# A change to a kernel

A Trainium2 kernel in raw Bass. Each change is traced through the code before it is run; then its result is given, and at the end why.

## The inputs

The reference program's inputs, by name, type and shape:

~~~text
r_dense_features: float32 [512, 128]
ids: int32 [512, 26]
tbl_0: float32 [12500, 128]
tbl_1: float32 [1000, 128]
tbl_2: float32 [12500, 128]
tbl_3: float32 [1250, 128]
tbl_4: float32 [125000, 128]
tbl_5: float32 [1000, 128]
tbl_6: float32 [1250, 128]
tbl_7: float32 [1000, 128]
tbl_8: float32 [12500, 128]
tbl_9: float32 [1250, 128]
tbl_10: float32 [1250, 128]
tbl_11: float32 [1250, 128]
tbl_12: float32 [1000, 128]
tbl_13: float32 [1250, 128]
tbl_14: float32 [12500, 128]
tbl_15: float32 [1000, 128]
tbl_16: float32 [12500, 128]
tbl_17: float32 [12500, 128]
tbl_18: float32 [1250, 128]
tbl_19: float32 [12500, 128]
tbl_20: float32 [1000, 128]
tbl_21: float32 [1000, 128]
tbl_22: float32 [1000, 128]
tbl_23: float32 [1000, 128]
tbl_24: float32 [1250, 128]
tbl_25: float32 [12500, 128]
W_top1: float32 [607, 512]
b_top1: float32 [512]
W_top2: float32 [512, 256]
b_top2: float32 [256]
W_top3: float32 [256, 1]
~~~

## The kernel

This version passes the check below.

~~~python
from contextlib import ExitStack
import concourse.bass as bass
from concourse import mybir
P = 128
NT = 26
F = NT + 1
BLK = 4
NB = -(-F // BLK)
FP = NB * BLK
D = 128
TB = 128
H1, H2 = 512, 256
N1, N2 = H1 // P, H2 // P
SEL = [1, 5, 7, 12, 15, 20, 21, 22]
NS = len(SEL)
GAT = [f for f in range(NT) if f not in SEL]
RP, RC = 125, 8
NBUF = 3
ACT_ROWS = 2
SLOTS = [1 + f for f in SEL] + [0] + [1 + f for f in GAT]
Q = 4
SQ = TB // Q
HALVES = 2
SH = SQ // HALVES
BLOCKS = [[0, 0, 0, 0, 4, 4, 4],
          [4, 1, 1, 1, 1, 5, 5],
          [5, 5, 2, 2, 2, 2, 6],
          [6, 6, 6, 3, 3, 3, 3]]
assert sorted(sorted((BLOCKS[q][r], r)) for q in range(Q) for r in range(NB)) == \
    [[r, i] for r in range(NB) for i in range(r, NB)]
def block_copies(level):
    copies = []
    for q in range(Q):
        ends = [r + 1 for r in range(NB) if r + 1 == NB or BLOCKS[q][r + 1] != BLOCKS[q][r]][::-1]
        if level < len(ends):
            copies.append((q, BLK * ends[level], BLOCKS[q][ends[level] - 1]))
    return copies
LEVELS = 3
assert block_copies(LEVELS - 1) and not block_copies(LEVELS)
TG = 4
WARM = 12
NX = 1 + len(GAT)
NG = 6
SIZES = [NX // NG + (g < NX % NG) for g in range(NG)]
GROUPS = [(sum(SIZES[:g]), SIZES[g]) for g in range(NG)]
assert max(SIZES) <= TG and NG % 2 == 0
ALU = mybir.AluOpType
ACT = mybir.ActivationFunctionType
F32 = mybir.dt.float32
F32R = mybir.dt.float32r
I32 = mybir.dt.int32
U32 = mybir.dt.uint32
def dlrm_tower(nc, dense, ids, picks, tables, w_dense, w_pairs, w2, w3, b1, b2, out):
    B = dense.shape[0]
    T = B // TB
    with ExitStack() as ctx:
        def sb(name, shape, dt=F32):
            return ctx.enter_context(nc.sbuf_tensor(name, shape, dt))
        def ps(name, shape):
            return ctx.enter_context(nc.psum_tensor(name, shape, F32))
        def sem(name):
            return ctx.enter_context(nc.semaphore(name))
        picks_sb = [sb(f"picks{n}_sb", [P, B], I32) for n in range(NS)]
        table = [sb(f"table{n}", [RP, RC, D]) for n in range(NS)]
        t_hi = [sb(f"t_hi{n}", [RP, RC, D], F32R) for n in range(NBUF)]
        t_lo = [sb(f"t_lo{n}", [RP, RC, D], F32R) for n in range(NBUF)]
        onehot = [sb(f"onehot{n}", [RP, RC, B], F32R) for n in range(NBUF)]
        away = [sb(f"away{n}", [RP, ACT_ROWS, B]) for n in range(2)]
        rows_i = sb("rows_i", [P, RC], I32)
        rows = sb("rows", [P, RC])
        rows_neg = sb("rows_neg", [P, RC])
        picked = sb("picked", [P, NS, B])
        ids_sb = sb("ids_sb", [P, T, NT], I32)
        X = [sb(f"X{i}", [P, NX, D]) for i in range(2)]
        XT = sb("XT", [P, TB, FP])
        denseT = [sb(f"denseT{i}", [P, TB]) for i in range(2)]
        Z = sb("Z", [P, BLK, TB])
        h1 = sb("h1", [P, N1, TB])
        h2 = sb("h2", [P, N2, TB])
        y = sb("y", [1, B])
        w_dense_sb = sb("w_dense_sb", [P, 2, H1])
        wd = sb("wd", [P, H1])
        w_pairs_sb = sb("w_pairs_sb", [P, BLK, H1])
        w2_sb = sb("w2_sb", [P, N1, H2])
        w3_sb = sb("w3_sb", [P, N2])
        b1_sb = sb("b1_sb", [P, N1])
        b2_sb = sb("b2_sb", [P, N2])
        ident = sb("ident", [P, P])
        pT = [ps(f"pT{k}", [P, TG, TB]) for k in range(2)]
        pG = [ps(f"pG{s}", [P, 512]) for s in range(2)]
        p1 = [ps("p1_first", [P, N1 - 1, TB]), ps("p1_last", [P, 1, TB])]
        p2 = [ps(f"p2_{n}", [P, TB]) for n in range(N2)]
        pY = p2[0][0:1, :]
        ids_in = sem("ids_in")
        dense_in = [sem(f"dense_in{i}") for i in range(2)]
        gathered = [[sem(f"gathered{i}_{g}") for g in range(NG)] for i in range(2)]
        picks_in = [sem(f"picks_in{n}") for n in range(NS)]
        table_in = [sem(f"table_in{n}") for n in range(NS)]
        wd_in = sem("wd_in")
        w1_in = sem("w1_in")
        rest_in = sem("rest_in")
        zeroed = sem("zeroed")
        ident_ready = sem("ident_ready")
        rows_made = sem("rows_made")
        rows_ready = sem("rows_ready")
        rows_neg_ready = sem("rows_neg_ready")
        pads_ready = sem("pads_ready")
        wd_ready = sem("wd_ready")
        hi_ready = sem("hi_ready")
        away_ready = sem("away_ready")
        onehot_dve = sem("onehot_dve")
        onehot_act = sem("onehot_act")
        lo_ready = sem("lo_ready")
        picked_done = sem("picked_done")
        picked_ready = sem("picked_ready")
        xt_picked = sem("xt_picked")
        transposed = [sem(f"transposed{k}") for k in range(2)]
        xt_copied = [sem(f"xt_copied{k}") for k in range(2)]
        gram_done = [sem(f"gram_done{s}") for s in range(2)]
        z_dve = sem("z_dve")
        z_act = sem("z_act")
        l1_done = [sem("l1_first_done"), sem("l1_last_done")]
        h1_ready = [sem("h1_first_ready"), sem("h1_last_ready")]
        l2_done = [sem(f"l2_done{n}") for n in range(N2)]
        h2_ready = [sem(f"h2_ready{n}") for n in range(N2)]
        l3_done = sem("l3_done")
        y_ready = sem("y_ready")
        stored = sem("stored")
        def copy_products(copy, s, level, quadrants):
            for j in quadrants:
                src = pG[s][32 * j:32 * j + FP, 0:SH * FP].rearrange("p (b c) -> p c b", c=FP)
                b = j * SQ + s * SH
                for q, end, i in block_copies(level):
                    last = copy(Z[32 * q:32 * q + end, :, b:b + SH], src[0:end, BLK * i:BLK * i + BLK, :])
            return last
        def copy_group(copy, g):
            x, n = GROUPS[g]
            return copy(XT[:, :, NS + x:NS + x + n].rearrange("p b f -> p f b"), pT[g % 2][:, 0:n, :])
        block = ctx.enter_context(nc.Block())
        @block.sync
        def _(sp):
            sp.dma_start(ids_sb[:], ids.rearrange("(t p) f -> p t f", p=TB)).then_inc(ids_in, 16)
            for n in range(NS):
                sp.dma_start(picks_sb[n][:], picks[n, :].partition_broadcast(P)).then_inc(picks_in[n], 16)
                sp.dma_start(table[n][:], tables[SEL[n]].rearrange("(p c) d -> p c d", c=RC)) \
                    .then_inc(table_in[n], 16)
                if n == 1:
                    for par in range(2):
                        sp.dma_start(X[par][:, 0, :], dense[par * TB:(par + 1) * TB, :]).then_inc(dense_in[par], 16)
            sp.dma_start(w_dense_sb[:], w_dense).then_inc(wd_in, 16)
            sp.dma_start(w_pairs_sb[:], w_pairs).then_inc(w1_in, 16)
            sp.dma_start(w2_sb[:], w2).then_inc(rest_in, 16)
            sp.dma_start(w3_sb[:], w3).then_inc(rest_in, 16)
            sp.dma_start(b1_sb[:], b1).then_inc(rest_in, 16)
            sp.dma_start(b2_sb[:], b2).then_inc(rest_in, 16)
            for t in range(2, T):
                sp.wait_ge(transposed[0], NG // 2 * (t - 2) + 1)
                sp.dma_start(X[t % 2][:, 0, :], dense[t * TB:(t + 1) * TB, :]).then_inc(dense_in[t % 2], 16)
            sp.wait_ge(y_ready, T)
            sp.dma_start(out.rearrange("b o -> o b"), y[:]).then_inc(stored, 16)
            sp.wait_ge(stored, 16)
        @block.gpsimd
        def _(pool):
            pool.iota(rows_i[:], [[1, RC]], base=0, channel_multiplier=RC).then_inc(rows_made, 1)
            pool.memset(ident[:], 0.0).then_inc(zeroed, 1)
            pool.wait_ge(zeroed, 1)
            pool.affine_select(out=ident[:], in_=ident[:], compare_op=ALU.not_equal, fill=1.0, base=0,
                               pattern=[[-1, P]], channel_multiplier=1).then_inc(ident_ready, 1)
            pool.wait_ge(ids_in, 16)
            for t in range(T):
                for g, (x0, n) in enumerate(GROUPS):
                    if t >= 2:
                        pool.wait_ge(transposed[g % 2], NG // 2 * (t - 2) + g // 2 + 1)
                    for x in range(max(x0, 1), x0 + n):
                        f = GAT[x - 1]
                        at = ids_sb[:, t, f:f + 1].bitcast(U32)
                        pool.indirect_dma_start(X[t % 2][:, x, :], None, tables[f], bass.IndirectOffsetOnAxis(at, 0)) \
                            .then_inc(gathered[t % 2][g], 16)
        @block.vector
        def _(dve):
            def copy_transposed(t, g):
                dve.wait_ge(transposed[0], NG // 2 * t + g // 2 + 1)
                if g == 0:
                    dve.tensor_copy(denseT[t % 2][:], pT[0][:, 0, :])
                copy_group(dve.tensor_copy, g).then_inc(xt_copied[0], 1)
            def relu_h2(t):
                dve.wait_ge(l2_done[1], t + 1)
                dve.tensor_scalar(h2[:, 1, :], p2[1][:], b2_sb[:, 1:2], 0.0, ALU.add, ALU.max).then_inc(h2_ready[1], 1)
            dve.wait_ge(rows_made, 1)
            dve.tensor_copy(rows[:], rows_i[:]).then_inc(rows_ready, 1)
            dve.memset(XT[:, :, F:FP], 0.0).then_inc(pads_ready, 1)
            dve.memset(Z[:], 0.0).then_inc(pads_ready, 1)
            dve.wait_ge(rows_ready, 1)
            for n in range(NS):
                dve.wait_ge(picks_in[n], 16)
                if n >= NBUF:
                    dve.wait_ge(picked_done, n - NBUF + 1)
                for c in range(ACT_ROWS, RC):
                    last = dve.tensor_scalar(onehot[n % NBUF][:, c, :], picks_sb[n][0:RP, :], rows[0:RP, c:c + 1], None,
                                             ALU.is_equal)
                last.then_inc(onehot_dve, 1)
                dve.wait_ge(hi_ready, n + 1)
                dve.tensor_tensor(t_lo[n % NBUF][:], table[n][:], t_hi[n % NBUF][:].bitcast(F32),
                                  ALU.subtract).then_inc(lo_ready, 1)
            for g in range(0, NG, 2):
                copy_transposed(0, g)
            dve.wait_ge(wd_in, 16)
            dve.tensor_tensor(wd[:], w_dense_sb[:, 0, :], w_dense_sb[:, 1, :], ALU.add).then_inc(wd_ready, 1)
            dve.wait_ge(pads_ready, 2)
            for t in range(T):
                for s in range(HALVES):
                    dve.wait_ge(gram_done[s], t + 1)
                    for level in range(LEVELS):
                        if level >= 1:
                            dve.wait_ge(z_dve, (t * HALVES + s) * LEVELS + level)
                        copy_products(dve.tensor_copy, s, level, (0, 1)).then_inc(z_dve, 1)
                if 1 <= t < T - 1:
                    relu_h2(t - 1)
                if t + 1 < T - 1:
                    for g in range(0, NG, 2):
                        copy_transposed(t + 1, g)
                dve.wait_ge(l1_done[0], t + 1)
                for n in range(N1 - 1):
                    last = dve.tensor_scalar(h1[:, n, :], p1[0][:, n, :], b1_sb[:, n:n + 1], 0.0, ALU.add, ALU.max)
                last.then_inc(h1_ready[0], 1)
                if t == T - 2:
                    copy_transposed(t + 1, 0)
                    relu_h2(t)
                    copy_transposed(t + 1, 2)
                    copy_transposed(t + 1, 4)
            relu_h2(T - 1)
        @block.scalar
        def _(act):
            def copy_transposed(t, g):
                act.wait_ge(transposed[1], NG // 2 * t + g // 2 + 1)
                copy_group(act.copy, g).then_inc(xt_copied[1], 1)
            def copy_picked(t):
                act.copy(XT[:, :, 0:NS].rearrange("p b f -> p f b"), picked[:, :, t * TB:(t + 1) * TB]) \
                    .then_inc(xt_picked, 1)
            def relu_h2(t):
                act.wait_ge(l2_done[0], t + 1)
                act.activation(h2[:, 0, :], p2[0][:], ACT.Relu, bias=b2_sb[:, 0:1]).then_inc(h2_ready[0], 1)
            def copy_y(t):
                act.wait_ge(l3_done, t + 1)
                act.copy(y[:, t * TB:(t + 1) * TB], pY).then_inc(y_ready, 1)
            act.wait_ge(rows_made, 1)
            act.activation(rows_neg[:], rows_i[:], ACT.Copy, scale=-1.0).then_inc(rows_neg_ready, 1)
            act.wait_ge(rows_neg_ready, 1)
            for n in range(NS):
                act.wait_ge(picks_in[n], 16)
                if n >= 2:
                    act.wait_ge(onehot_act, n - 1)
                for c in range(ACT_ROWS):
                    last = act.activation(away[n % 2][:, c, :], picks_sb[n][0:RP, :], ACT.Abs,
                                          bias=rows_neg[0:RP, c:c + 1])
                last.then_inc(away_ready, 1)
                act.wait_ge(table_in[n], 16)
                if n >= NBUF:
                    act.wait_ge(picked_done, n - NBUF + 1)
                act.copy(t_hi[n % NBUF][:], table[n][:]).then_inc(hi_ready, 1)
                act.wait_ge(away_ready, n + 1)
                act.activation(onehot[n % NBUF][:, 0:ACT_ROWS, :], away[n % 2][:], ACT.Relu, bias=1.0, scale=-1.0) \
                    .then_inc(onehot_act, 1)
                if n >= 1:
                    act.wait_ge(picked_done, n)
                    act.copy(picked[:, n - 1, :], pG[(n - 1) % 2][:]).then_inc(picked_ready, 1)
            act.wait_ge(picked_done, NS)
            act.copy(picked[:, NS - 1, :], pG[(NS - 1) % 2][:]).then_inc(picked_ready, 1)
            act.wait_ge(picked_ready, NS)
            copy_picked(0)
            for g in range(1, NG, 2):
                copy_transposed(0, g)
            act.wait_ge(pads_ready, 2)
            act.wait_ge(rest_in, 64)
            for t in range(T):
                for s in range(HALVES):
                    act.wait_ge(gram_done[s], t + 1)
                    for level in range(LEVELS):
                        if level >= 1:
                            act.wait_ge(z_act, (t * HALVES + s) * LEVELS + level)
                        copy_products(act.copy, s, level, (2, 3)).then_inc(z_act, 1)
                if 1 <= t < T - 1:
                    relu_h2(t - 1)
                if t + 1 < T - 1:
                    copy_picked(t + 1)
                    copy_transposed(t + 1, 1)
                if 1 <= t < T - 1:
                    copy_y(t - 1)
                if t + 1 < T - 1:
                    copy_transposed(t + 1, 3)
                    copy_transposed(t + 1, 5)
                act.wait_ge(l1_done[1], t + 1)
                act.activation(h1[:, N1 - 1, :], p1[1][:, 0, :], ACT.Relu, bias=b1_sb[:, N1 - 1:N1]) \
                    .then_inc(h1_ready[1], 1)
                if t == T - 2:
                    copy_picked(t + 1)
                    copy_transposed(t + 1, 1)
                    relu_h2(t)
                    copy_transposed(t + 1, 3)
                    copy_y(t)
                    copy_transposed(t + 1, 5)
            relu_h2(T - 1)
            copy_y(T - 1)
        @block.tensor
        def _(pe):
            def warm_up(n):
                for _ in range(n):
                    pe.matmul(pT[0][:, 0, :], ident[:], ident[:], start=True, stop=True)
            def transpose_group(t, g):
                x, n = GROUPS[g]
                if g == 0:
                    pe.wait_ge(dense_in[t % 2], 16 * (t // 2 + 1))
                pe.wait_ge(gathered[t % 2][g], 16 * (n - (g == 0)) * (t // 2 + 1))
                if NG * t + g >= 2:
                    pe.wait_ge(xt_copied[g % 2], NG // 2 * t + g // 2)
                for f in range(n):
                    last = pe.transpose(pT[g % 2][:, f, :], X[t % 2][:, x + f, :], ident[:])
                last.then_inc(transposed[g % 2], 1)
            def gram(t):
                for k in range(2):
                    pe.wait_ge(xt_copied[k], NG // 2 * (t + 1))
                pe.wait_ge(xt_picked, t + 1)
                if t >= 1:
                    pe.wait_ge(z_dve, HALVES * LEVELS * t)
                    pe.wait_ge(z_act, HALVES * LEVELS * t)
                for s in range(HALVES):
                    for i in range(SH):
                        for j in range(Q):
                            x = XT[:, j * SQ + s * SH + i, :]
                            last = pe.matmul(pG[s][32 * j:32 * j + FP, i * FP:(i + 1) * FP], x, x,
                                             start=True, stop=True)
                    last.then_inc(gram_done[s], 1)
            def layer1_dense(t):
                if t >= 1:
                    for k in range(2):
                        pe.wait_ge(h1_ready[k], t)
                for n in range(N1):
                    pe.matmul(p1[n // (N1 - 1)][:, n % (N1 - 1), :], wd[:, n * P:(n + 1) * P], denseT[t % 2][:],
                              start=(n in (0, N1 - 1)), stop=False, skip_group_check=True)
            def layer1_pairs(t, chunks):
                if 0 in chunks:
                    pe.wait_ge(z_dve, HALVES * LEVELS * (t + 1))
                    pe.wait_ge(z_act, HALVES * LEVELS * (t + 1))
                for n in chunks:
                    for m in range(BLK):
                        last = pe.matmul(p1[n // (N1 - 1)][:, n % (N1 - 1), :],
                                         w_pairs_sb[:, m, n * P:(n + 1) * P], Z[:, m, :],
                                         start=False, stop=(m == BLK - 1), skip_group_check=True)
                    if n >= N1 - 2:
                        last.then_inc(l1_done[n - (N1 - 2)], 1)
            def layer2(t):
                pe.wait_ge(h1_ready[0], t + 1)
                if t >= 1:
                    pe.wait_ge(y_ready, t)
                for m in range(N1):
                    if m == N1 - 1:
                        pe.wait_ge(h1_ready[1], t + 1)
                    for n in range(N2):
                        last = pe.matmul(p2[n][:], w2_sb[:, m, n * P:(n + 1) * P], h1[:, m, :],
                                         start=(m == 0), stop=(m == N1 - 1))
                        if m == N1 - 1:
                            last.then_inc(l2_done[n], 1)
            def layer3(t):
                for n in range(N2):
                    pe.wait_ge(h2_ready[n], t + 1)
                    last = pe.matmul(pY, w3_sb[:, n:n + 1], h2[:, n, :], start=(n == 0), stop=(n == N2 - 1))
                last.then_inc(l3_done, 1)
            pe.wait_ge(ident_ready, 1)
            warm_up(WARM)
            for n in range(NS):
                pe.wait_ge(onehot_act, n + 1)
                pe.wait_ge(onehot_dve, n + 1)
                pe.wait_ge(lo_ready, n + 1)
                if n >= 2:
                    pe.wait_ge(picked_ready, n - 1)
                for c in range(RC):
                    pe.matmul(pG[n % 2][:], t_hi[n % NBUF][:, c, :], onehot[n % NBUF][:, c, :],
                              start=(c == 0), stop=False)
                    last = pe.matmul(pG[n % 2][:], t_lo[n % NBUF][:, c, :], onehot[n % NBUF][:, c, :],
                                     start=False, stop=(c == RC - 1))
                last.then_inc(picked_done, 1)
            for g in range(NG):
                transpose_group(0, g)
            pe.wait_ge(pads_ready, 2)
            pe.wait_ge(wd_ready, 1)
            pe.wait_ge(w1_in, 16)
            pe.wait_ge(rest_in, 64)
            for t in range(T):
                gram(t)
                if t + 1 < T - 1:
                    transpose_group(t + 1, 0)
                    transpose_group(t + 1, 1)
                if 1 <= t < T - 1:
                    layer2(t - 1)
                layer1_dense(t)
                if 1 <= t < T - 1:
                    layer3(t - 1)
                layer1_pairs(t, [0])
                if t + 1 < T - 1:
                    transpose_group(t + 1, 2)
                    transpose_group(t + 1, 3)
                layer1_pairs(t, [1])
                if t + 1 < T - 1:
                    transpose_group(t + 1, 4)
                    transpose_group(t + 1, 5)
                layer1_pairs(t, [2, 3])
                if t == T - 2:
                    transpose_group(t + 1, 0)
                    transpose_group(t + 1, 1)
                    layer2(t)
                    transpose_group(t + 1, 2)
                    transpose_group(t + 1, 3)
                    layer3(t)
                    transpose_group(t + 1, 4)
                    transpose_group(t + 1, 5)
            layer2(T - 1)
            layer3(T - 1)
def kernel(**inputs):
    import numpy as np
    import concourse.bacc as bacc
    from concourse.bass_utils import run_bass_kernel_spmd
    ids = np.asarray(inputs["ids"])
    w1 = np.asarray(inputs["W_top1"])
    B = ids.shape[0]
    none = w1.shape[0]
    row = np.full((P, BLK), none)
    for q in range(Q):
        for f in range(F):
            for m in range(BLK):
                g = BLK * BLOCKS[q][f // BLK] + m
                if g < F and (f < g or g // BLK != f // BLK):
                    a, b = sorted((SLOTS[f], SLOTS[g]))
                    row[32 * q + f, m] = D + a * (2 * F - a - 1) // 2 + b - a - 1
    padded = np.concatenate([w1, np.zeros((1, H1), w1.dtype)])
    arrays = {
        "dense": np.asarray(inputs["r_dense_features"]),
        "ids": ids,
        "picks": ids[:, SEL].T,
        "w_dense": np.stack([w1[0:D], w1[none - D:none]], axis=1),
        "w_pairs": padded[row],
        "w2": np.asarray(inputs["W_top2"]).reshape(N1, P, H2).transpose(1, 0, 2),
        "w3": np.asarray(inputs["W_top3"]).reshape(N2, P).T,
        "b1": np.asarray(inputs["b_top1"]).reshape(N1, P).T,
        "b2": np.asarray(inputs["b_top2"]).reshape(N2, P).T,
    }
    for f in range(NT):
        arrays[f"tbl_{f}"] = np.asarray(inputs[f"tbl_{f}"])
    arrays = {f"in_{k}": np.ascontiguousarray(a) for k, a in arrays.items()}
    nc = bacc.Bacc("TRN2", target_bir_lowering=False, num_devices=1)
    ap = {k[3:]: nc.dram_tensor(k, a.shape, mybir.dt.from_np(a.dtype), kind="ExternalInput").ap()
          for k, a in arrays.items()}
    out = nc.dram_tensor("out_y", (B, 1), F32, kind="ExternalOutput").ap()
    dlrm_tower(nc, ap["dense"], ap["ids"], ap["picks"], [ap[f"tbl_{f}"] for f in range(NT)], ap["w_dense"],
               ap["w_pairs"], ap["w2"], ap["w3"], ap["b1"], ap["b2"], out)
    return run_bass_kernel_spmd(nc, [arrays], core_ids=[0]).results[0]["out_y"]
~~~

## The check

Each version is built for the chip and then run in the instruction-level simulator with its race detector on. The run must end, and the outputs must be finite and agree with the reference within bounds. A version can fail by a data race, a semaphore race, a deadlock, NaN or inf, wrong values, a read of memory that it has not written, or a refusal by the build. The simulator fills memory that was never written with NaN and refuses most reads of bytes that still belong to an earlier tile.

## Change 1, to the kernel above

~~~diff
--- before.py
+++ after.py
@@ -38,7 +38,7 @@
 LEVELS = 3
 assert block_copies(LEVELS - 1) and not block_copies(LEVELS)
 TG = 4
-WARM = 12
+WARM = 10
 NX = 1 + len(GAT)
 NG = 6
 SIZES = [NX // NG + (g < NX % NG) for g in range(NG)]
@@ -89,8 +89,9 @@
         pT = [ps(f"pT{k}", [P, TG, TB]) for k in range(2)]
         pG = [ps(f"pG{s}", [P, 512]) for s in range(2)]
         p1 = [ps("p1_first", [P, N1 - 1, TB]), ps("p1_last", [P, 1, TB])]
-        p2 = [ps(f"p2_{n}", [P, TB]) for n in range(N2)]
-        pY = p2[0][0:1, :]
+        p2 = [ps(f"p2_{n}", [P, 512]) for n in range(N2)]
+        p_picked = [[p2[1], pG[0], pG[1]][(NS - 1 - n) % 3] for n in range(NS)]
+        pY = p2[0][0:1, 0:TB]
         ids_in = sem("ids_in")
         dense_in = [sem(f"dense_in{i}") for i in range(2)]
         gathered = [[sem(f"gathered{i}_{g}") for g in range(NG)] for i in range(2)]
@@ -185,7 +186,7 @@
                 copy_group(dve.tensor_copy, g).then_inc(xt_copied[0], 1)
             def relu_h2(t):
                 dve.wait_ge(l2_done[1], t + 1)
-                dve.tensor_scalar(h2[:, 1, :], p2[1][:], b2_sb[:, 1:2], 0.0, ALU.add, ALU.max).then_inc(h2_ready[1], 1)
+                dve.tensor_scalar(h2[:, 1, :], p2[1][:, 0:TB], b2_sb[:, 1:2], 0.0, ALU.add, ALU.max).then_inc(h2_ready[1], 1)
             dve.wait_ge(rows_made, 1)
             dve.tensor_copy(rows[:], rows_i[:]).then_inc(rows_ready, 1)
             dve.memset(XT[:, :, F:FP], 0.0).then_inc(pads_ready, 1)
@@ -196,12 +197,12 @@
                 if n >= NBUF:
                     dve.wait_ge(picked_done, n - NBUF + 1)
                 for c in range(ACT_ROWS, RC):
-                    last = dve.tensor_scalar(onehot[n % NBUF][:, c, :], picks_sb[n][0:RP, :], rows[0:RP, c:c + 1], None,
-                                             ALU.is_equal)
-                last.then_inc(onehot_dve, 1)
-                dve.wait_ge(hi_ready, n + 1)
-                dve.tensor_tensor(t_lo[n % NBUF][:], table[n][:], t_hi[n % NBUF][:].bitcast(F32),
-                                  ALU.subtract).then_inc(lo_ready, 1)
+                    if c == ACT_ROWS + 2:
+                        dve.wait_ge(hi_ready, n + 1)
+                        dve.tensor_tensor(t_lo[n % NBUF][:], table[n][:], t_hi[n % NBUF][:].bitcast(F32),
+                                          ALU.subtract).then_inc(lo_ready, 1)
+                    dve.tensor_scalar(onehot[n % NBUF][:, c, :], picks_sb[n][0:RP, :], rows[0:RP, c:c + 1], None,
+                                      ALU.is_equal).then_inc(onehot_dve, 1)
             for g in range(0, NG, 2):
                 copy_transposed(0, g)
             dve.wait_ge(wd_in, 16)
@@ -234,12 +235,15 @@
             def copy_transposed(t, g):
                 act.wait_ge(transposed[1], NG // 2 * t + g // 2 + 1)
                 copy_group(act.copy, g).then_inc(xt_copied[1], 1)
+            def copy_product(n):
+                act.wait_ge(picked_done, n + 1)
+                act.copy(picked[:, n, :], p_picked[n][:]).then_inc(picked_ready, 1)
             def copy_picked(t):
                 act.copy(XT[:, :, 0:NS].rearrange("p b f -> p f b"), picked[:, :, t * TB:(t + 1) * TB]) \
                     .then_inc(xt_picked, 1)
             def relu_h2(t):
                 act.wait_ge(l2_done[0], t + 1)
-                act.activation(h2[:, 0, :], p2[0][:], ACT.Relu, bias=b2_sb[:, 0:1]).then_inc(h2_ready[0], 1)
+                act.activation(h2[:, 0, :], p2[0][:, 0:TB], ACT.Relu, bias=b2_sb[:, 0:1]).then_inc(h2_ready[0], 1)
             def copy_y(t):
                 act.wait_ge(l3_done, t + 1)
                 act.copy(y[:, t * TB:(t + 1) * TB], pY).then_inc(y_ready, 1)
@@ -247,6 +251,10 @@
             act.activation(rows_neg[:], rows_i[:], ACT.Copy, scale=-1.0).then_inc(rows_neg_ready, 1)
             act.wait_ge(rows_neg_ready, 1)
             for n in range(NS):
+                act.wait_ge(table_in[n], 16)
+                if n >= NBUF:
+                    act.wait_ge(picked_done, n - NBUF + 1)
+                act.copy(t_hi[n % NBUF][:], table[n][:]).then_inc(hi_ready, 1)
                 act.wait_ge(picks_in[n], 16)
                 if n >= 2:
                     act.wait_ge(onehot_act, n - 1)
@@ -254,22 +262,21 @@
                     last = act.activation(away[n % 2][:, c, :], picks_sb[n][0:RP, :], ACT.Abs,
                                           bias=rows_neg[0:RP, c:c + 1])
                 last.then_inc(away_ready, 1)
-                act.wait_ge(table_in[n], 16)
-                if n >= NBUF:
-                    act.wait_ge(picked_done, n - NBUF + 1)
-                act.copy(t_hi[n % NBUF][:], table[n][:]).then_inc(hi_ready, 1)
                 act.wait_ge(away_ready, n + 1)
                 act.activation(onehot[n % NBUF][:, 0:ACT_ROWS, :], away[n % 2][:], ACT.Relu, bias=1.0, scale=-1.0) \
                     .then_inc(onehot_act, 1)
-                if n >= 1:
-                    act.wait_ge(picked_done, n)
-                    act.copy(picked[:, n - 1, :], pG[(n - 1) % 2][:]).then_inc(picked_ready, 1)
+                if n >= 2:
+                    copy_product(n - 2)
+            copy_product(NS - 2)
+            copy_transposed(0, 1)
+            act.wait_ge(picked_ready, NS - 1)
+            act.copy(XT[:, :, 0:NS - 1].rearrange("p b f -> p f b"), picked[:, 0:NS - 1, 0:TB]).then_inc(xt_picked, 1)
             act.wait_ge(picked_done, NS)
-            act.copy(picked[:, NS - 1, :], pG[(NS - 1) % 2][:]).then_inc(picked_ready, 1)
+            act.copy(XT[:, :, NS - 1], p_picked[NS - 1][:, 0:TB]).then_inc(xt_picked, 1)
+            for g in range(3, NG, 2):
+                copy_transposed(0, g)
+            copy_product(NS - 1)
             act.wait_ge(picked_ready, NS)
-            copy_picked(0)
-            for g in range(1, NG, 2):
-                copy_transposed(0, g)
             act.wait_ge(pads_ready, 2)
             act.wait_ge(rest_in, 64)
             for t in range(T):
@@ -319,7 +326,7 @@
             def gram(t):
                 for k in range(2):
                     pe.wait_ge(xt_copied[k], NG // 2 * (t + 1))
-                pe.wait_ge(xt_picked, t + 1)
+                pe.wait_ge(xt_picked, t + 2)
                 if t >= 1:
                     pe.wait_ge(z_dve, HALVES * LEVELS * t)
                     pe.wait_ge(z_act, HALVES * LEVELS * t)
@@ -356,7 +363,7 @@
                     if m == N1 - 1:
                         pe.wait_ge(h1_ready[1], t + 1)
                     for n in range(N2):
-                        last = pe.matmul(p2[n][:], w2_sb[:, m, n * P:(n + 1) * P], h1[:, m, :],
+                        last = pe.matmul(p2[n][:, 0:TB], w2_sb[:, m, n * P:(n + 1) * P], h1[:, m, :],
                                          start=(m == 0), stop=(m == N1 - 1))
                         if m == N1 - 1:
                             last.then_inc(l2_done[n], 1)
@@ -368,18 +375,26 @@
             pe.wait_ge(ident_ready, 1)
             warm_up(WARM)
             for n in range(NS):
-                pe.wait_ge(onehot_act, n + 1)
-                pe.wait_ge(onehot_dve, n + 1)
-                pe.wait_ge(lo_ready, n + 1)
-                if n >= 2:
-                    pe.wait_ge(picked_ready, n - 1)
-                for c in range(RC):
-                    pe.matmul(pG[n % 2][:], t_hi[n % NBUF][:, c, :], onehot[n % NBUF][:, c, :],
-                              start=(c == 0), stop=False)
-                    last = pe.matmul(pG[n % 2][:], t_lo[n % NBUF][:, c, :], onehot[n % NBUF][:, c, :],
-                                     start=False, stop=(c == RC - 1))
+                if n >= 3:
+                    pe.wait_ge(picked_ready, n - 2)
+                pe.wait_ge(hi_ready, n + 1)
+                for i, c0 in enumerate([*range(ACT_ROWS, RC, 2), *range(0, ACT_ROWS, 2)]):
+                    for part in (t_hi, t_lo):
+                        for c in (c0, c0 + 1):
+                            if part is t_hi and c >= ACT_ROWS:
+                                pe.wait_ge(onehot_dve, (RC - ACT_ROWS) * n + c - ACT_ROWS + 1)
+                            elif part is t_hi:
+                                pe.wait_ge(onehot_act, n + 1)
+                            elif i == 0:
+                                pe.wait_ge(lo_ready, n + 1)
+                            last = pe.matmul(p_picked[n][:], part[n % NBUF][:, c, :], onehot[n % NBUF][:, c, :],
+                                             start=(part is t_hi and c == ACT_ROWS),
+                                             stop=(part is t_lo and c == ACT_ROWS - 1))
+                    if n == NS - 1 and i == 0:
+                        transpose_group(0, 0)
+                        transpose_group(0, 1)
                 last.then_inc(picked_done, 1)
-            for g in range(NG):
+            for g in range(2, NG):
                 transpose_group(0, g)
             pe.wait_ge(pads_ready, 2)
             pe.wait_ge(wd_ready, 1)
~~~

### Trace

1. Hunks in order.
 - `WARM` goes from 12 to 10.
 - `p2[n]` widens to [P, 512]. `p_picked` rotates products over `p2[1]`, `pG[0]`, `pG[1]`. `pY` becomes `p2[0][0:1, 0:TB]`.
 - DVE `relu_h2` reads `p2[1][:, 0:TB]`.
 - DVE one-hot loop: `onehot_dve` now rises once per row, and the `t_lo` subtract sits at c == 4.
 - ACT: new `copy_product`; `relu_h2` sliced; the `t_hi` copy moves to the loop head; product copies lag by two; the t = 0 fill of `XT` is split into two writes with two `xt_picked` increments.
 - PE `gram` waits `xt_picked` at t + 2. `layer2` writes `p2[n][:, 0:TB]`.
 - PE product loop: chunk pairs, finer waits, and transpose groups 0 and 1 placed inside product 7.

2. PSUM space. `pT` is 4·128·4 = 2048 bytes each, `pG` 2048 each, `p1` 1536 and 512, `p2` now 2048 each. The sum is 14336 of 16384 bytes. If every tensor takes a whole bank, the count is 2+2+2+2 = 8 banks, exactly full. The whole-bank reading fits `start=(n in (0, N1 - 1))`: were `p1_last` in the bank of `p1_first`, its start would clear the bits of the first three chunks, since the Trainium skill's PSUM page says a first matmul clears the whole 2 KiB bank. Both placements fit, and `p2[0]` and `p2[1]` each own a bank.

3. `p_picked` by `(NS - 1 - n) % 3` with NS = 8: n = 0 pG[0], 1 p2[1], 2 pG[1], 3 pG[0], 4 p2[1], 5 pG[1], 6 pG[0], 7 p2[1]. Reuse distance is 3. Can PE overwrite an uncopied product? At n = 3 it waits `picked_ready` 1, which is copy 0; at n = 7 it waits 5, which is copy 4 of `p2[1]`. `copy_product` runs on ACT in the order 0..7, so each count names one copy. Copy n-1 or n-2 running beside product n reads another bank. Closed by `pe.wait_ge(picked_ready, n - 2)`.

4. DVE counts. `RC` is 8 and `ACT_ROWS` 2, so c runs 2..7: six increments per n, 48 in all. PE waits `6 * n + c - 1`: n = 0, c = 2 gives 1; n = 3, c = 5 gives 22, and DVE's increment for that row is 18 + 4 = 22; n = 7, c = 7 gives 48. The subtract raises only `lo_ready`, so the count is undisturbed. Its read of `table[n]` follows `hi_ready`, whose ACT producer waited `table_in[n]`.

5. PE accumulation order: c0 takes 2, 4, 6, 0; each pair does two `t_hi` then two `t_lo`. Start falls on `t_hi`, c = 2, the first matmul; stop on `t_lo`, c = 1, the last. All 16 row-parts are covered once. Is `t_lo` read early? At i == 0 the wait `lo_ready` n + 1 precedes both low matmuls. Rows 0 and 1 wait `onehot_act`. `t_hi` is guarded by `hi_ready`. No uncovered operand remains.

6. Buffer reuse with NBUF = 3. ACT writes `t_hi[n % 3]` and later `onehot` rows 0..1 after `picked_done` n - 2, which is product n - 3. DVE's read of the old `t_hi` is covered as well, because product n - 3 itself waited `lo_ready`. DVE writes `onehot` and `t_lo` after the same `picked_done` wait at its loop head. `away[n % 2]` keeps its `onehot_act` n - 1 wait and its `away_ready` wait. These orders hold.

7. Deadlock in the product phase? ACT trip n ends in `copy_product(n - 2)`, needing product n - 2. That needs `onehot_act` n - 1 (ACT trip n - 2), DVE trip n - 2, and `picked_ready` n - 4 (copy n - 5, ACT trip n - 3). All lie earlier. DVE trip n waits `hi_ready` n + 1, given at the head of ACT trip n, which needs only product n - 3 and, from trip n - 1, copy n - 3. At n = 7, PE needs `picked_ready` 5, done in ACT trip 6, and the ACT and DVE trips 7. No cycle.

8. Transposes inside product 7. Groups 0 and 1 have `NG * t + g` below 2, so no `xt_copied` wait; they wait `dense_in[0]` 16, `gathered[0][0]` 16·3 and `gathered[0][1]` 16·3. Pool waits on PE only for t >= 2, and SP issues dense before the later tables. They write `pT`, not `p2[1]`, so the open group's bits stand. `last` in `transpose_group` is local, so `picked_done` still hangs on the final matmul. Outside, range(2, NG) does the rest: each group once.

9. ACT after the loop: copy 6, then `copy_transposed(0, 1)` waiting `transposed[1]` 1, which PE gives mid-product 7 with no need of ACT beyond trip 7. Then `picked_ready` 7 and the write of `XT[:, :, 0:7]` from `picked[:, 0:7, 0:TB]`, both [128, 7, 128]. Then `picked_done` 8 and column 7 from `p2[1][:, 0:TB]`, [128, 128]. PE group 3 needs `xt_copied[1]` 1, already made; group 5 needs 2, made by ACT's group 3 copy. DVE's groups 0, 2, 4 follow likewise. Nothing circular.

10. `gram(0)` waits `xt_picked` 2, both parts. It overwrites `pG[0]` (product 6) and `pG[1]` (product 5): ACT waited `picked_ready` 7 before the first `xt_picked`, so both reads are complete. `gram(1)` waits 3, satisfied by `copy_picked(1)`; `gram(T-1)` waits T + 1, matching 2 + (T - 1). `copy_picked(1)` reads `picked` slot 7 after `picked_ready` 8, and rewrites `XT` after ACT's `gram_done` waits.

11. Can `layer2(0)` overwrite `p2[1]` while `copy_product(7)` still reads it? Its m = 0 matmuls wait only DVE's `h1_ready[0]`. At t = 1, however, `gram(1)` came before it and waited `z_act` 6; ACT raised `z_act` only after `picked_ready` 8, so the copy had completed. For T = 2 the wait in `layer1_pairs(0, [0])` gives the same bound. The later `relu_h2` and `pY` reads use the 0:TB columns that `layer2` and `layer3` write.

12. Operands: ACT and DVE may read PSUM per the PSUM page, matmul outputs of 512 fp32 fill one bank, and SBUF tensors are unchanged. Fewer warm-up matmuls alter no result.

13. The forecast is a pass. The riskiest new access is product 7 living in `p2[1]` until its late copy; `act.wait_ge(picked_ready, NS)` before the `z_act` increments closes it, and the rotation is closed by `picked_ready` n - 2.

Verdict before the run: it passes the check (chance of passing: 92 in 100).

### Result

The version passed the check.

## Why change 1 passed

A near version failed with a data race:

~~~text
PsumBankConflict: PSUM bank conflict (core 0): PE WRITE(pG1) and the earlier Activation READ(pG1) both use PSUM bank 3, partitions 0-31, and nothing orders them: the earlier instruction is Activation instruction #46 and engine PE is only synchronized with Activation instructions through #45.
Prior Instruction I-741 : ACT TensorCopy wait:S[picked_done]>=8 out=[dt.float32@picked_set+3584:[[4096, 128], [1, 512]]] in=[dt.float32@pG1_set:[[512, 128], [1, 512]]]  update:S[picked_ready]++1
[cut]
~~~

From that version to this one:

~~~diff
--- before.py
+++ after.py
@@ -91,5 +91,5 @@
         p1 = [ps("p1_first", [P, N1 - 1, TB]), ps("p1_last", [P, 1, TB])]
         p2 = [ps(f"p2_{n}", [P, 512]) for n in range(N2)]
-        p_picked = [pG[0], pG[1], p2[1]]
+        p_picked = [[p2[1], pG[0], pG[1]][(NS - 1 - n) % 3] for n in range(NS)]
         pY = p2[0][0:1, 0:TB]
         ids_in = sem("ids_in")
@@ -238,5 +238,5 @@
             def copy_product(n):
                 act.wait_ge(picked_done, n + 1)
-                act.copy(picked[:, n, :], p_picked[n % 3][:]).then_inc(picked_ready, 1)
+                act.copy(picked[:, n, :], p_picked[n][:]).then_inc(picked_ready, 1)
             def copy_picked(t):
                 act.copy(XT[:, :, 0:NS].rearrange("p b f -> p f b"), picked[:, :, t * TB:(t + 1) * TB]) \
@@ -273,5 +273,5 @@
             act.copy(XT[:, :, 0:NS - 1].rearrange("p b f -> p f b"), picked[:, 0:NS - 1, 0:TB]).then_inc(xt_picked, 1)
             act.wait_ge(picked_done, NS)
-            act.copy(XT[:, :, NS - 1], p_picked[(NS - 1) % 3][:, 0:TB]).then_inc(xt_picked, 1)
+            act.copy(XT[:, :, NS - 1], p_picked[NS - 1][:, 0:TB]).then_inc(xt_picked, 1)
             for g in range(3, NG, 2):
                 copy_transposed(0, g)
@@ -388,5 +388,5 @@
                             elif i == 0:
                                 pe.wait_ge(lo_ready, n + 1)
-                            last = pe.matmul(p_picked[n % 3][:], part[n % NBUF][:, c, :], onehot[n % NBUF][:, c, :],
+                            last = pe.matmul(p_picked[n][:], part[n % NBUF][:, c, :], onehot[n % NBUF][:, c, :],
                                              start=(part is t_hi and c == ACT_ROWS),
                                              stop=(part is t_lo and c == ACT_ROWS - 1))
~~~

The easiest place to break is the late copy of the last product. PE's `gram(0)` overwrites `pG[0]` and `pG[1]` after `pe.wait_ge(xt_picked, t + 2)` and `xt_copied[k]` at 3. None of these waits covers `copy_product(NS - 1)`, which ACT issues after the second `xt_picked` and after the copies of groups 3 and 5.

What keeps it right is `p_picked = [[p2[1], pG[0], pG[1]][(NS - 1 - n) % 3] for n in range(NS)]`. It puts product 7 in `p2[1]`, product 6 in `pG[0]` and product 5 in `pG[1]`. ACT passes `act.wait_ge(picked_ready, NS - 1)` before either `xt_picked` increment, so copies 0 to 6 are complete when `gram(0)` starts.

The near version used `p_picked[n % 3]` over `[pG[0], pG[1], p2[1]]`: 7 % 3 = 1, so product 7 sat in `pG[1]`. The message names that copy: `picked_set+3584` is 7 · 512, its wait is `picked_done` 8, and it reads `pG1_set`. PE was synchronized through ACT #45 and the copy is #46; #45 is likely the group 5 copy.

`p2[1]` is next written by `layer2(0)`, which follows a PE wait for `z_act` 6. ACT raises `z_act` only after `act.wait_ge(picked_ready, NS)`. The bank rule is the message's, and the PSUM page agrees.

On a chip. No chip run of this version is shown, and a pass in the simulator leaves that open.

The trace in hindsight. The forecast was right. Steps 3 and 10 decided it: product 7 is in `p2[1]`, and the two `pG` banks hold products 6 and 5, whose copies precede `xt_picked`. Step 11 closes the later overwrite of `p2[1]`; its `z_act` value, 2 · 3 · 1 = 6, recounts correctly.

Step 7 is false in one phrase: the head of ACT trip n "needs only product n-3 and, from trip n-1, copy n-3". It also needs `act.wait_ge(table_in[n], 16)`, and earlier trips need `picks_in`. SP issues those loads with no wait on an engine, so the absence of a cycle stands.

Step 2 left two bank placements open. The message puts `pG1` in bank 3, and either placement supports the conclusion. No step rested on a left-out line.

To carry over. When a copy out of PSUM is moved behind the increment that releases the next writer, find which bank that copy reads for the last trip's index, and check that the released writer does not use that bank.
